# A change to a kernel

A Trainium2 kernel in raw Bass. Each change is traced through the code before it is run; then its result is given, and at the end why.

## The inputs

The reference program's inputs, by name, type and shape:

~~~text
L0_attn_resid_pre: float32 [2, 1024, 256]
L0_attn_W_Q: float32 [16, 256, 128]
L0_attn_W_K: float32 [16, 256, 128]
L0_attn_W_V: float32 [16, 256, 128]
L0_attn_W_O: float32 [16, 128, 256]
L0_attn_b_Q: float32 [16, 128]
L0_attn_b_K: float32 [16, 128]
L0_attn_b_V: float32 [16, 128]
L0_attn_b_O: float32 [256]
L0_ffn_lut: float32 [16]
L0_ffn_gate_idx: int32 [688, 256]
L0_ffn_up_idx: int32 [688, 256]
L0_ffn_down_idx: int32 [256, 688]
L1_attn_W_in: float32 [256, 768]
L1_attn_b_in: float32 [768]
L1_attn_W_out: float32 [256, 256]
L1_attn_b_out: float32 [256]
L1_attn_gamma: float32 [256]
L1_attn_beta: float32 [256]
L1_ffn_w_fc: float32 [640, 256]
L1_ffn_w_proj: float32 [256, 640]
~~~

## The kernel

This version passes the check below. Parts that the changes do not touch are left out, as marked.

~~~python
from contextlib import ExitStack
import concourse.bass as bass
from concourse import mybir
F32 = mybir.dt.float32
F32R = mybir.dt.float32r
I32 = mybir.dt.int32
ALU = mybir.AluOpType
ACT = mybir.ActivationFunctionType
AX = mybir.AxisListType
P = 128
B, S, D = 2, 1024, 256
T = B * S // P
KT = D // P
H, DH = 16, 128
CH = 512
# ... lines 16 to 18 left out
IT = 6
# ... lines 20 to 22 left out
HID = 640
HT = HID // P
# ... lines 25 to 38 left out
def wait(eng, sem, value):
    if not isinstance(value, int) or value > 0:
        eng.wait_ge(sem, value)
def split_products(pe, out, parts, **flags):
    n = len(parts)
    for i, (whi, wlo, xhi, xlo) in enumerate(parts):
        pe.matmul(out, whi, xhi, start=(i == 0), stop=False, **flags)
        pe.matmul(out, whi, xlo, start=False, stop=False, **flags)
        last = pe.matmul(out, wlo, xhi, start=False, stop=(i == n - 1), **flags)
    return last
def front_block(nc, x, idx, lut, b_o, ident_d, acc, xt_hi, xt_lo, ident):
    G = 4
    TG = T // G
    WG = KT * INTER
    WCOLS = 2 * WG + IT * D
    with ExitStack() as ctx:
        def sb(name, shape, dt=F32):
            return ctx.enter_context(nc.sbuf_tensor(name, shape, dt))
        def pb(name, shape):
            return ctx.enter_context(nc.psum_tensor(name, shape, F32))
# ... lines 59 to 65 left out
        xn = sb("f_xn", [P, T, D])
# ... lines 67 to 76 left out
        h32 = sb("f_h32", [P, 2, CH])
        ht_hi = sb("f_ht_hi", [P, IT, CH], F32R)
        ht_lo = sb("f_ht_lo", [P, IT, CH], F32R)
# ... lines 80 to 88 left out
        var_done = sem("f_var_done")
        std_done = sem("f_std_done")
        rstd_done = sem("f_rstd_done")
# ... lines 92 to 105 left out
        h_done = sem("f_h_done")
# ... lines 107 to 123 left out
        def _(act):
# ... lines 125 to 136 left out
            def candidates(m):
# ... lines 138 to 144 left out
                for j in range(LUT // 2):
                    act.activation(candidate(m, j, cols), bit[:, m % 2, 0, 0:cols], ACT.Identity,
                                   bias=lut_sb[:, 2 * j:2 * j + 1],
                                   scale=dlut[:, j:j + 1]).then_inc(cand_done, 1)
# ... lines 149 to 189 left out
        def _(dve):
# ... lines 191 to 204 left out
            for g in range(G):
                ts = range(g * TG, (g + 1) * TG)
                dve.wait_ge(x_in[g], 16)
                for t in ts:
                    last = dve.bn_stats(stats[:, t, :], acc[:, t, :])
                last.then_inc(stats_done, 1)
                dve.wait_ge(stats_done, 2 * g + 1)
                for t in ts:
                    last = dve.bn_aggr(mv[:, t, :], stats[:, t, :])
# ... lines 214 to 217 left out
            for g in range(G):
# ... lines 219 to 222 left out
                for t in range(g * TG, (g + 1) * TG):
                    last = dve.tensor_scalar(xn[:, t, :], acc[:, t, :], mv[:, t, 0:1], rstd[:, t:t + 1],
# ... lines 225 to 261 left out
        def _(pe):
            pe.wait_ge(ident_in, 16)
            for n in range(G * KT):
# ... lines 265 to 268 left out
                for t in range(TG):
                    last = pe.transpose(gate[n % 2][:, t * P:(t + 1) * P],
# ... lines 271 to 278 left out
            def down_products(c, i):
                m = ISIZE[i]
                pe.wait_ge(hlo_done, c * IT + i + 1)
                for t in range(TG):
# ... lines 283 to 286 left out
                    last = pe.matmul(o, lo, wd_hi[0:m, i, :], start=False, stop=(i == IT - 1))
# ... lines 288 to 305 left out
def heads_block(nc, w_qkv, w_o, tri_d, cos_d, sin_d, rec_rows, acc, xt_hi, xt_lo, ident):
# ... lines 307 to 321 left out
    with ExitStack() as ctx:
# ... lines 323 to 354 left out
        scores = [ctx.enter_context(nc.psum_tensor(f"a_scores{i}", [P, S], F32)) for i in range(2)]
# ... lines 356 to 380 left out
        tr_done = sem("a_tr_done")
# ... lines 382 to 390 left out
        out_done = sem("a_out_done")
# ... lines 392 to 464 left out
        def _(act):
# ... lines 466 to 477 left out
            def slot(u):
# ... lines 479 to 487 left out
                def exp(w, t):
                    act.wait_ge(nmax_done, w.count(8, t + 1))
                    r = e[:, t % 4, 0:(t + 1) * P]
                    act.activation(r, r, ACT.Exp, bias=nmax[:, w.batch, t:t + 1],
                                   scale=1.0).then_inc(exp_done, 1)
# ... lines 493 to 517 left out
                def z_upper(c):
# ... lines 519 to 522 left out
                    act.activation(z_hi[:, c * CH:(c + 1) * CH], z[:, c, :], ACT.Copy).then_inc(zhi_done, 1)
                for j in range(QT):
# ... lines 525 to 541 left out
                    if u.exists() and u.o % 2 and j == 1:
                        act.wait_ge(raw_o_in, u.head() * 16 + 16)
                        if (v_ + -1).exists():
                            act.wait_ge(out_done, (v_ + -1).count(4, 4))
                        act.activation(wo_hi[:, :], raw_o[:, :], ACT.Copy).then_inc(wohi_done, 1)
# ... lines 547 to 563 left out
        def _(pool):
            def weights_lo(a, b, done):
                pool.wait_ge(whi_done, done)
                pool.tensor_tensor(w_lo[:, a:b, :, :],
                                   raw[:, a * MQKV:b * MQKV].rearrange("p (m k n) -> p m k n", m=b - a, k=KT),
                                   w_hi[:, a:b, :, :].bitcast(F32), ALU.subtract).then_inc(wlo_done, 1)
            def slot(u):
                n, v_ = u + 1, u + -1
                def mask(w, j):
                    pool.wait_ge(sign_done, w.count(8, j + 1))
                    d = g[:, j % 4, j * P:(j + 1) * P]
                    pool.tensor_tensor(d, d, tri[:, :], ALU.mult).then_inc(mask_done, 1)
                def mult(w, t):
                    pool.wait_ge(exp_done, w.count(8, t + 1))
                    a = g[:, t % 4, 0:(t + 1) * P]
                    pool.tensor_tensor(a, a, e[:, t % 4, 0:(t + 1) * P], ALU.mult).then_inc(mult_done, 1)
                def rotation_sum(m):
                    pool.wait_ge(rot_done, n.count(4, m + 1))
                    pool.tensor_tensor(rot_a[:, m % 2, :], rot_a[:, m % 2, :], rot_b[:, m % 2, :],
                                       ALU.add).then_inc(rotsum_done, 1)
                def qk_lower(m):
# ... lines 585 to 587 left out
                    pool.tensor_tensor(qk_lo[:, n.batch, mat, r], rot_a[:, m % 2, :],
                                       qk_hi[:, n.batch, mat, r].bitcast(F32),
                                       ALU.subtract).then_inc(qklo_done, 1)
                for j in range(QT):
# ... lines 592 to 601 left out
                    if u.exists() and u.o % 2 and j == 1:
                        pool.wait_ge(wohi_done, u.head() + 1)
                        pool.tensor_tensor(wo_lo[:, :], raw_o[:, :], wo_hi[:, :].bitcast(F32),
                                           ALU.subtract).then_inc(wolo_done, 1)
# ... lines 606 to 623 left out
        def _(dve):
            def slot(u):
                n, v_ = u + 1, u + -1
                def magnitudes(j):
# ... lines 628 to 631 left out
                    dve.tensor_tensor_reduce(e[:, j % 4, 0:(j + 1) * P], scores[j % 2][:, 0:(j + 1) * P],
                                             g[:, j % 4, 0:(j + 1) * P], SCALE, 0.0, ALU.mult, ALU.max,
                                             top[:, u.batch, j:j + 1]).wait_op(tables_in, 32, "sem-ge").then_inc(max_done, 1)
                    dve.wait_ge(max_done, u.count(8, j + 1))
                    dve.tensor_scalar(nmax[:, u.batch, j:j + 1], top[:, u.batch, j:j + 1], -1.0, None,
                                      ALU.mult).then_inc(nmax_done, 1)
                def rotate(m):
                    mat, c = (KMAT, QMAT)[m % 2], m // 2
                    dve.wait_ge(proj_done, n.count(6, m + 1))
                    dve.wait_ge(whi_done, n.head() * 2 + 2)
                    if m >= 2:
                        dve.wait_ge(qklo_done, n.count(4, m - 1))
                    elif u.exists():
                        dve.wait_ge(qklo_done, u.count(4, m + 3))
                    ps = place(u, "proj", 1, m)
                    r = slice(c * CH, (c + 1) * CH)
                    dve.scalar_tensor_tensor(out=rot_a[:, m % 2, :], in0=ps[:, :], scalar=bias[:, mat:mat + 1],
                                             in1=cos[:, r], op0=ALU.add, op1=ALU.mult)
                    for a, b in ((0, 64), (64, 0)):
                        last = dve.scalar_tensor_tensor(
                            out=rot_b[b:b + 64, m % 2, :], in0=ps[a:a + 64, :],
                            scalar=bias[a:a + 64, mat:mat + 1], in1=sin[a:a + 64, r],
                            op0=ALU.add, op1=ALU.mult)
                    last.then_inc(rot_done, 1)
                def weights_t(d, t):
                    w = u + d
                    half, col = t // 4, t % 4 * P
                    for job in range(TJ[t], TJ[t + 1]):
                        a = 4 * (job - TJ[t])
                        b = min(a + 4, t + 1)
                        dve.wait_ge(tr_done, w.count(12, job + 1))
                        if job == TJ[t] and (w + -1).exists():
                            dve.wait_ge(pv_done, (w + -1).count(2, half + 1))
                        src = place(u, "tr", d, job)[:, 0:(b - a) * P].rearrange("p (k n) -> p k n", n=P)
                        dve.tensor_copy(wt[half][:, a:b, col:col + P], src).then_inc(wt_done, 1)
                def reciprocals(w, c):
                    dve.wait_ge(sum_done, w.count(8, 4 * c + 4))
                    dve.tensor_scalar(den_eps[:, c, :], den[:, w.batch, 4 * c:4 * c + 4], 1e-6, None,
                                      ALU.add).then_inc(dene_done, 1)
# ... lines 671 to 674 left out
                    dve.reciprocal(rec[:, c, :], den_eps[:, c, :]).then_inc(rec_done, 1)
                def normalise(slot_, d, c):
                    w = u + -1
                    dve.wait_ge(pv_done, w.count(2, c + 1))
                    dve.wait_ge(rec_in[c], w.count(16, 16))
                    if (w + -1).exists():
                        dve.wait_ge(zlo_done, (w + -1).count(2, c + 1))
                    dve.tensor_tensor(z[:, c, :], place(slot_, "pv", d, c)[:, :], rec_bc[:, c, :],
                                      ALU.mult).then_inc(z_done, 1)
                def z_lower(c):
                    dve.wait_ge(zhi_done, v_.count(2, c + 1))
                    r = slice(c * CH, (c + 1) * CH)
                    dve.tensor_tensor(z_lo[:, r], z[:, c, :], z_hi[:, r].bitcast(F32),
                                      ALU.subtract).then_inc(zlo_done, 1)
                def add_out(q):
                    dve.wait_ge(out_done, v_.count(4, q + 1))
                    if (v_ + -1).exists():
                        dve.wait_ge(acc_done, (v_ + -1).count(4, q + 1))
                    t = acc[:, v_.batch * QT + 2 * q:v_.batch * QT + 2 * q + 2, :]
                    dve.tensor_tensor(t, t, place(u, "out", -1, q)[:, :].rearrange("p (t n) -> p t n", t=2),
                                      ALU.add).then_inc(acc_done, 1)
                for j in range(QT):
                    if n.exists() and 1 <= j <= 4:
                        rotate(j - 1)
# ... lines 699 to 703 left out
                    if v_.exists():
                        if j == 0:
                            normalise(v_, 0, 0)
# ... lines 707 to 712 left out
                        if j == 4:
                            normalise(u, -1, 1)
# ... lines 715 to 734 left out
        def _(pe):
            def slot(u):
                n, v_ = u + 1, u + -1
                def score(w, j):
# ... lines 739 to 741 left out
                    q = slice(j * P, (j + 1) * P)
                    q_hi, q_lo = qk_hi[:, w.batch, QMAT, q], qk_lo[:, w.batch, QMAT, q]
                    for a in range(0, (j + 1) * P, CH):
                        r = slice(a, min(a + CH, (j + 1) * P))
                        last = split_products(pe, scores[j % 2][:, r],
                                              [(q_hi, q_lo, qk_hi[:, w.batch, KMAT, r],
                                                qk_lo[:, w.batch, KMAT, r])])
                    last.then_inc(scores_done, 1)
                def project(m):
# ... lines 751 to 754 left out
                    r = slice(n.batch * S + c * CH, n.batch * S + (c + 1) * CH)
                    split_products(pe, bank[:, :],
                                   [(w_hi[:, mat, kt, :], w_lo[:, mat, kt, :], xt_hi[:, kt, r], xt_lo[:, kt, r])
                                    for kt in range(KT)]).then_inc(proj_done, 1)
                def transposes(d, t):
                    pe.wait_ge(mult_done, (u + d).count(8, t + 1))
                    for job in range(TJ[t], TJ[t + 1]):
                        a = 4 * (job - TJ[t])
                        bank = take_bank(pe, u, "tr", d, job)
                        for k in range(a, min(a + 4, t + 1)):
                            last = pe.transpose(bank[:, (k - a) * P:(k - a + 1) * P],
                                                g[:, t % 4, k * P:(k + 1) * P], ident[:, :])
                        last.then_inc(tr_done, 1)
                def value_product(d, c, part):
# ... lines 769 to 775 left out
                    for k in range(4 * part, 4 * part + 4):
                        a = max(k - 4 * c, 0) * P
                        last = pe.matmul(bank[:, a:CH], v[:, w.batch, k, :], wt[c][:, k, a:CH],
                                         start=(k == 0), stop=(k == 4 * c + 3))
                    if part == c:
                        last.then_inc(pv_done, 1)
                def values_transpose(c):
                    pe.wait_ge(vt_done, n.count(2, c + 1))
                    bank = take_bank(pe, u, "vtr", 1, c)
                    for k in range(4):
                        last = pe.transpose(bank[:, k * P:(k + 1) * P], vt[:, c, k * P:(k + 1) * P],
                                            ident[:, :])
                    last.then_inc(vtr_done, 1)
                def output(q):
# ... lines 790 to 792 left out
                    for i in range(2):
                        r = slice((2 * q + i) * P, (2 * q + i + 1) * P)
# ... lines 795 to 797 left out
                        last = pe.matmul(o, z_lo[:, r], wo_hi[:, :], start=False, stop=True)
                    last.then_inc(out_done, 1)
# ... lines 800 to 831 left out
def back_block(nc, w_in_d, b_q_d, b_kv_d, w_out_d, b_out_d, gb_d, w_fc_d, w_proj_d, cos_d, sin_d, out,
               acc, xt_hi, xt_lo, ident):
    G = 4
    TG = T // G
    TB = S // P
    R = D // 4
    NW = HID * D
    with ExitStack() as ctx:
        def sb(name, shape, dt=F32):
            return ctx.enter_context(nc.sbuf_tensor(name, shape, dt))
        def pb(name, shape):
            return ctx.enter_context(nc.psum_tensor(name, shape, F32))
        def sem(name):
            return ctx.enter_context(nc.semaphore(name))
        stats = sb("b_stats", [P, 2, T, 6])
        mv = sb("b_mv", [P, 2, T, 2])
        veps = sb("b_veps", [P, 2, T])
        std = sb("b_std", [P, 2, T])
        rstd = sb("b_rstd", [P, 2, T])
        xn = sb("b_xn", [P, T, D])
# ... lines 852 to 854 left out
        w_in = sb("b_w_in", [P, KT * 3 * D])
        w_in_hi = sb("b_w_in_hi", [P, KT, 3 * D], F32R)
        w_in_lo = sb("b_w_in_lo", [P, KT, 3 * D], F32R)
        gb = sb("b_gb", [P, 2 * KT])
        b_q = sb("b_b_q", [P, KT])
        b_kv = sb("b_b_kv", [P, 2 * D])
        b_out = sb("b_b_out", [P, D])
        kv = sb("b_kv", [P, TB, 2 * D])
        rot = sb("b_rot", [P, 2, 2, TB, R])
        cos = sb("b_cos", [P, TB, R])
        sin = sb("b_sin", [P, TB, R])
        squares = sb("b_squares", [P, 2, TB])
        norms = sb("b_norms", [P, 2, TB])
        normp = sb("b_normp", [P, TB])
        inv = sb("b_inv", [P, TB])
        a_col = sb("b_a_col", [P, KT])
        w_out = sb("b_w_out", [P, KT, D])
        w_a = sb("b_w_a", [P, KT, D])
        w_a_hi = sb("b_w_a_hi", [P, KT, D], F32R)
        w_a_lo = sb("b_w_a_lo", [P, KT, D], F32R)
        w_raw = sb("b_w_raw", [P, 2, HT * D])
        w_ter = sb("b_w_ter", [P, 2, HT * D], F32R)
        wsum = sb("b_wsum", [P, 2])
        wmean = sb("b_wmean", [P, 2])
        thr = sb("b_thr", [P, 2])
        nthr = sb("b_nthr", [P, 2])
        ones = sb("b_ones", [P, P])
        r32 = sb("b_r32", [P, 2, CH])
        h32 = sb("b_h32", [P, 2, CH])
        ht_hi = sb("b_ht_hi", [P, HT, CH], F32R)
        ht_lo = sb("b_ht_lo", [P, HT, CH], F32R)
        trb = [pb(f"b_tr{i}", [P, CH]) for i in range(2)]
        kvb = [pb(f"b_kvb{i}", [P, CH]) for i in range(2)]
        qb = [pb(f"b_qb{i}", [P, CH]) for i in range(2)]
        small = pb("b_small", [P, CH])
        w_in_in = sem("b_w_in_in")
        small_in = sem("b_small_in")
        w_raw_in = sem("b_w_raw_in")
        stat = sem("b_stat")
        var_done = sem("b_var_done")
        std_done = sem("b_std_done")
        rstd_done = sem("b_rstd_done")
        norm1 = sem("b_norm1")
        norm2 = sem("b_norm2")
        res_done = sem("b_res_done")
        tr_done = sem("b_tr_done")
        shift_done = sem("b_shift_done")
        thi_done = sem("b_thi_done")
        tlo_done = sem("b_tlo_done")
        wih_done = sem("b_wih_done")
        wil_done = sem("b_wil_done")
        ones_done = sem("b_ones_done")
        wsum_done = sem("b_wsum_done")
        wtot_done = sem("b_wtot_done")
        wmean_done = sem("b_wmean_done")
        tern = sem("b_tern")
        kv_proj = sem("b_kv_proj")
        kv_done = sem("b_kv_done")
        sq_done = sem("b_sq_done")
        norms_done = sem("b_norms_done")
        inv_done = sem("b_inv_done")
        rotk = sem("b_rotk")
        rotv = sem("b_rotv")
        prod_done = sem("b_prod_done")
        a_done = sem("b_a_done")
        acol_done = sem("b_acol_done")
        wa_done = sem("b_wa_done")
        wah_done = sem("b_wah_done")
        wal_done = sem("b_wal_done")
        q_proj = sem("b_q_proj")
        q_done = sem("b_q_done")
        qh_done = sem("b_qh_done")
        ql_done = sem("b_ql_done")
        fc_done = sem("b_fc_done")
        relu_done = sem("b_relu_done")
        h_done = sem("b_h_done")
        hh_done = sem("b_hh_done")
        hl_done = sem("b_hl_done")
        y_done = sem("b_y_done")
        out_done = sem("b_out_done")
# ... lines 935 to 942 stand in the diff
            eng.tensor_tensor(re, re, sin[:, :, :], ALU.mult).then_inc(done, 1)
            eng.wait_ge(done, base + 2)
            eng.tensor_tensor(im, im, cos[:, :, :], ALU.mult).then_inc(done, 1)
            eng.wait_ge(done, base + 4)
            eng.tensor_tensor(im, im, re, ALU.add).then_inc(done, 1)
            eng.wait_ge(done, base + 5)
            eng.tensor_tensor(re, rot[:, m, 0, :, :], rot[:, m, 1, :, :], ALU.subtract).then_inc(done, 1)
        @block.sync
        def _(sp):
            sp.dma_start(w_raw[:, 0, :], w_fc_d).then_inc(w_raw_in, 16)
            sp.dma_start(w_raw[:, 1, :], w_proj_d).then_inc(w_raw_in, 16)
            sp.dma_start(w_in[:, :], w_in_d).then_inc(w_in_in, 16)
            sp.dma_start(gb[:, :], gb_d).then_inc(small_in, 16)
            sp.dma_start(b_q[:, :], b_q_d).then_inc(small_in, 16)
            sp.dma_start(b_kv[:, :], b_kv_d[0, :].partition_broadcast(P)).then_inc(small_in, 16)
            sp.dma_start(b_out[:, :], b_out_d[0, :].partition_broadcast(P)).then_inc(small_in, 16)
            sp.dma_start(cos[:, :, :], cos_d).then_inc(small_in, 16)
            sp.dma_start(sin[:, :, :], sin_d).then_inc(small_in, 16)
            sp.dma_start(w_out[:, :, :], w_out_d).then_inc(small_in, 16)
            for g in range(G):
                sp.wait_ge(out_done, 2 * g + 2)
# ... lines 964 to 1001 stand in the diff
                act.wait_ge(wa_done, 2 * (b + 1))
                if b:
                    act.wait_ge(y_done, 4)
                act.activation(w_a_hi[:, :, :], w_a[:, :, :], ACT.Copy).then_inc(wah_done, 1)
            for g in range(G):
                for t in range(g * TG, (g + 1) * TG):
                    act.wait_ge(kv_done, t + 1)
# ... lines 1009 to 1015 stand in the diff
                    act.wait_ge(q_proj, n + 1)
                    if n >= 2:
                        act.wait_ge(ql_done, n - 1)
                    act.activation(yt[:, half, :], qb[half][:, :], ACT.Identity,
                                   bias=b_q[:, half:half + 1]).then_inc(q_done, 1)
                    act.wait_ge(q_done, n + 1)
                    act.wait_ge(q_proj, KT * (g + 1))
                    act.activation(yt_hi[:, half, g * CH:(g + 1) * CH], yt[:, half, :],
# ... lines 1024 to 1047 stand in the diff
            pool.wait_ge(wih_done, 1)
            pool.tensor_tensor(w_in_lo[:, :, :], w_in[:, :].rearrange("p (k n) -> p k n", k=KT),
                               w_in_hi[:, :, :].bitcast(F32), ALU.subtract).then_inc(wil_done, 1)
            pool.wait_ge(small_in, SMALL)
            for g in range(G):
                t = acc[:, g * TG:(g + 1) * TG, :]
                pool.wait_ge(norm1, g + 1)
                pool.tensor_tensor(t, t, xn[:, g * TG:(g + 1) * TG, :], ALU.add).then_inc(res_done, 1)
                pool.wait_ge(res_done, 2 * g + 1)
                pool.tensor_tensor(t, t, b_out[:, :].unsqueeze(1).to_broadcast([P, TG, D]),
# ... lines 1058 to 1064 stand in the diff
                                   ALU.subtract).then_inc(wal_done, 1)
                for n in range(2 * HT * b, 2 * HT * (b + 1)):
                    pool.wait_ge(hh_done, n + 1)
                    pool.tensor_tensor(ht_lo[:, n % HT, :], h32[:, n % 2, :],
                                       ht_hi[:, n % HT, :].bitcast(F32), ALU.subtract).then_inc(hl_done, 1)
        @block.vector
# ... lines 1071 to 1077 stand in the diff
                dve.wait_ge(stat, base + 1)
                for t in ts:
                    last = dve.bn_aggr(mv[:, which, t, :], stats[:, which, t, :])
                last.then_inc(stat, 1)
                dve.wait_ge(stat, base + 2)
# ... lines 1083 to 1098 stand in the diff
                    dve.tensor_tensor(xt_lo[:, kt, r], trb[n % 2][:, :], xt_hi[:, kt, r].bitcast(F32),
                                      ALU.subtract).then_inc(tlo_done, 1)
                else:
                    dve.tensor_tensor(yt_lo[:, kt, r], yt[:, kt, :], yt_hi[:, kt, r].bitcast(F32),
# ... lines 1103 to 1134 stand in the diff
                                  ALU.add).then_inc(acol_done, 1)
                dve.wait_ge(acol_done, b + 1)
                if b:
                    dve.wait_ge(wal_done, b)
# ... lines 1139 to 1150 stand in the diff
                    dve.wait_ge(qh_done, n + 1)
# ... lines 1152 to 1200 stand in the diff
                            last = pe.transpose(trb[n % 2][:, t * P:(t + 1) * P],
                                                xn[:, g * TG + t, kt * P:(kt + 1) * P], ident[:, :])
                        last.then_inc(tr_done, 1)
            def column_gate(b):
                pe.wait_ge(prod_done, b + 1)
                pe.wait_ge(inv_done, 2 * b + 2)
                if b == 0:
                    pe.wait_ge(wmean_done, 1)
# ... lines 1209 to 1220 stand in the diff
                    r = slice(t * P, (t + 1) * P)
                    split_products(pe, kvb[t % 2][:, :],
                                   [(yt_hi[:, kt, r], yt_lo[:, kt, r], w_in_hi[:, kt, D:3 * D],
                                     w_in_lo[:, kt, D:3 * D]) for kt in range(KT)]).then_inc(kv_proj, 1)
                for half in range(KT):
                    n = KT * g + half
                    if n >= 2:
                        pe.wait_ge(q_done, n - 1)
                    r, c = slice(g * CH, (g + 1) * CH), slice(half * P, (half + 1) * P)
# ... lines 1230 to 1256 stand in the diff
                    for i in range(2):
                        t = 2 * k + i
                        o = kvb[k][:, i * D:(i + 1) * D]
                        r = slice(g * CH + t * P, g * CH + (t + 1) * P)
                        for half in range(KT):
# ... lines 1262 to 1273 stand in the diff
    with ExitStack() as ctx:
        def sb(name, shape, dt=F32):
            return ctx.enter_context(nc.sbuf_tensor(name, shape, dt))
        acc = sb("acc", [P, T, D])
        xt_hi = sb("xt_hi", [P, KT, B * S], F32R)
        xt_lo = sb("xt_lo", [P, KT, B * S], F32R)
        ident = sb("ident", [P, P])
        front_block(nc, x, idx, lut, b_o, ident_d, acc, xt_hi, xt_lo, ident)
        heads_block(nc, w_qkv, w_o, tri_d, cos_t, sin_t, rec_rows, acc, xt_hi, xt_lo, ident)
        back_block(nc, w_in, b_q, b_kv, w_out, b_out, gb, w_fc, w_proj, cos_r, sin_r, out,
                   acc, xt_hi, xt_lo, ident)
def kernel(**inputs):
    import numpy as _np
    import concourse.bacc as _bacc
    from concourse import mybir as _mybir
    from concourse.bass_utils import run_bass_kernel_spmd as _run
    f32 = _np.float32
    a = {k: _np.asarray(v) for k, v in inputs.items()}
    def even_odd(w):
        return _np.concatenate([w[..., 0::2], w[..., 1::2]], -1)
    def even_odd_half(w):
        n = w.shape[-1] // 2
        return _np.concatenate([even_odd(w[..., :n]), w[..., n:]], -1)
    def tiles(w):
        return w.reshape(-1, P, w.shape[-1]).transpose(1, 0, 2).reshape(P, -1)
    w3 = _np.stack([even_odd(a["L0_attn_W_K"]), even_odd(a["L0_attn_W_Q"]), a["L0_attn_W_V"]], 1)
    b3 = _np.stack([even_odd(a["L0_attn_b_K"]), even_odd(a["L0_attn_b_Q"]), a["L0_attn_b_V"]], 2)
    w3 = w3.reshape(H, 3, KT, P, DH).transpose(0, 3, 1, 2, 4).reshape(H, P, 3 * KT * DH)
    w_qkv = _np.pad(_np.concatenate([w3, b3], -1), ((0, 1), (0, 0), (0, 0)))
    down = _np.zeros((IT, P, D), a["L0_ffn_down_idx"].dtype)
    for i in range(IT):
        down[i, :ISIZE[i]] = a["L0_ffn_down_idx"].T[IOFF[i]:IOFF[i] + ISIZE[i]]
    idx = _np.concatenate([tiles(a["L0_ffn_gate_idx"].T), tiles(a["L0_ffn_up_idx"].T),
                           down.transpose(1, 0, 2).reshape(P, -1)], 1)
    w_in = a["L1_attn_W_in"]
    w_in = _np.concatenate([even_odd_half(w_in[:, i * D:(i + 1) * D]) for i in range(3)], 1)
    b_in = _np.concatenate([even_odd_half(a["L1_attn_b_in"][i * D:(i + 1) * D]) for i in range(3)])
    w_out = even_odd_half(a["L1_attn_W_out"].T).T
# ... lines 1312 to 1314 left out
    arrays = {
# ... lines 1316 to 1321 left out
        "w_in": tiles(w_in),
        "b_q": b_in[:D].reshape(KT, P).T,
        "b_kv": b_in[D:].reshape(1, 2 * D),
        "w_out": w_out.reshape(KT, P, D).transpose(1, 0, 2),
        "b_out": a["L1_attn_b_out"].reshape(1, D),
        "gb": _np.concatenate([a["L1_attn_gamma"].reshape(KT, P).T, a["L1_attn_beta"].reshape(KT, P).T], 1),
        "w_fc": tiles(a["L1_ffn_w_fc"].T),
        "w_proj": tiles(a["L1_ffn_w_proj"].T),
        "ident": _np.eye(P, dtype=f32),
        "tri": _np.tril(_np.ones((P, P), f32)),
        "cos_t": _np.concatenate([cos.T, cos.T], 0),
        "sin_t": _np.concatenate([sin.T, -sin.T], 0),
# ... lines 1334 to 1345 left out
~~~

## The check

Each version is built for the chip and then run in the instruction-level simulator with its race detector on. The run must end, and the outputs must be finite and agree with the reference within bounds. A version can fail by a data race, a semaphore race, a deadlock, NaN or inf, wrong values, a read of memory that it has not written, or a refusal by the build. The simulator fills memory that was never written with NaN and refuses most reads of bytes that still belong to an earlier tile.

## Change 1, to the kernel above

~~~diff
--- before.py
+++ after.py
@@ -935,8 +935,11 @@
         stored = sem("b_stored")
         block = ctx.enter_context(nc.Block())
         out_v = out.rearrange("(g t p) d -> g p t d", p=P, t=TG)
-        def rotate(eng, m, done, base):
-            re, im = kv[:, :, m * D:m * D + R], kv[:, :, m * D + R:m * D + 2 * R]
+        kvs = [kv, xn[:, :, :].rearrange("p (t two) d -> p t (two d)", two=2)]
+        def rotate(eng, m, done, b):
+            re, im = (kvs[b][:, :, m * D + i * R:m * D + (i + 1) * R] for i in (0, 1))
+            base = 6 * b
+            wait(eng, done, base)
             eng.tensor_tensor(rot[:, m, 0, :, :], re, cos[:, :, :], ALU.mult).then_inc(done, 1)
             eng.tensor_tensor(rot[:, m, 1, :, :], im, sin[:, :, :], ALU.mult).then_inc(done, 1)
             eng.wait_ge(done, base + 1)
@@ -964,38 +967,41 @@
                 sp.dma_start(out_v[g], acc[:, g * TG:(g + 1) * TG, :]).then_inc(stored, 16)
             sp.wait_ge(stored, 16 * G)
         SMALL = 16 * 7
+        fcb = trb + qb
         @block.scalar
         def _(act):
             def roots(which, g):
-                act.wait_ge(var_done, 2 * g + which + 1)
+                act.wait_ge(var_done, G * which + g + 1)
                 s = slice(g * TG, (g + 1) * TG)
                 act.activation(std[:, which, s], veps[:, which, s], ACT.Sqrt).then_inc(std_done, 1)
             def upper(which, g, kt):
-                n = 4 * g + 2 * which + kt
+                n = KT * (G * which + g) + kt
                 r = slice(g * CH, (g + 1) * CH)
                 act.wait_ge(tr_done, n + 1)
                 if which == 0:
                     act.activation(xt_hi[:, kt, r], trb[n % 2][:, :], ACT.Copy).then_inc(thi_done, 1)
                     return
-                if n >= 4:
-                    act.wait_ge(tlo_done, n - 3)
+                if g:
+                    act.wait_ge(tlo_done, n - KT + 1)
                 act.activation(yt[:, kt, :], trb[n % 2][:, :], ACT.Identity, bias=gb[:, KT + kt:KT + kt + 1],
                                scale=gb[:, kt:kt + 1]).then_inc(shift_done, 1)
                 act.wait_ge(shift_done, KT * g + kt + 1)
                 act.activation(yt_hi[:, kt, r], yt[:, kt, :], ACT.Copy).then_inc(thi_done, 1)
+            for g in range(G):
+                roots(0, g)
+            act.wait_ge(w_in_in, 16)
+            act.activation(w_in_hi[:, :, :], w_in[:, :].rearrange("p (k n) -> p k n", k=KT),
+                           ACT.Copy).then_inc(wih_done, 1)
+            for g in range(G):
+                for kt in range(KT):
+                    upper(0, g, kt)
+                roots(1, g)
             act.wait_ge(w_raw_in, 32)
             for m in range(2):
                 act.activation(ht_hi[:, :, :].rearrange("p a b -> p (a b)")[:, m * HT * D:(m + 1) * HT * D],
                                w_raw[:, m, :], ACT.Abs, accum_out=wsum[:, m:m + 1]).then_inc(wsum_done, 1)
-            act.wait_ge(w_in_in, 16)
-            act.activation(w_in_hi[:, :, :], w_in[:, :].rearrange("p (k n) -> p k n", k=KT),
-                           ACT.Copy).then_inc(wih_done, 1)
             act.wait_ge(small_in, SMALL)
             for g in range(G):
-                roots(0, g)
-                for kt in range(KT):
-                    upper(0, g, kt)
-                roots(1, g)
                 for kt in range(KT):
                     upper(1, g, kt)
             def weights_a_hi(b):
@@ -1009,7 +1015,7 @@
                     for m in range(2):
                         if t or m:
                             act.wait_ge(sq_done, 2 * t + m)
-                        act.activation(small[:, D:2 * D], kv[:, t % TB, m * D:(m + 1) * D], ACT.Square,
+                        act.activation(small[:, D:2 * D], kvs[t // TB][:, t % TB, m * D:(m + 1) * D], ACT.Square,
                                        accum_out=squares[:, m, t % TB:t % TB + 1]).then_inc(sq_done, 1)
                 for half in range(KT):
                     n = KT * g + half
@@ -1024,24 +1030,28 @@
                                    ACT.Copy).then_inc(qh_done, 1)
                 if g % 2:
                     act.wait_ge(sq_done, 2 * (g + 1) * TG)
+                    wait(act, inv_done, g // 2)
                     act.activation(norms[:, :, :], squares[:, :, :], ACT.Sqrt).then_inc(norms_done, 1)
                 if g == 3:
                     weights_a_hi(0)
-            for g in range(G):
-                for i in range(HT):
-                    n = HT * g + i
-                    act.wait_ge(fc_done, n + 1)
-                    act.wait_ge(wmean_done, 1)
-                    if n >= 2:
-                        act.wait_ge(h_done, n - 1)
-                    act.activation(r32[:, n % 2, :], trb[n % 2][:, :], ACT.Relu,
-                                   scale=wmean[:, 0:1]).then_inc(relu_done, 1)
-                    act.wait_ge(h_done, n + 1)
-                    if g:
-                        act.wait_ge(y_done, 2 * g)
-                    act.activation(ht_hi[:, i, :], h32[:, n % 2, :], ACT.Copy).then_inc(hh_done, 1)
-                if g == 1:
+            def relu(n):
+                act.wait_ge(fc_done, n + 1)
+                act.wait_ge(wmean_done, 1)
+                if n >= 2:
+                    act.wait_ge(h_done, n - 1)
+                act.activation(r32[:, n % 2, :], fcb[n % 4][:, :], ACT.Relu,
+                               scale=wmean[:, 0:1]).then_inc(relu_done, 1)
+            def hidden_upper(n):
+                act.wait_ge(h_done, n + 1)
+                wait(act, y_done, 2 * (n // HT))
+                act.activation(ht_hi[:, n % HT, :], h32[:, n % 2, :], ACT.Copy).then_inc(hh_done, 1)
+            relu(0)
+            for n in range(G * HT):
+                if n + 1 < G * HT:
+                    relu(n + 1)
+                if n == 2 * HT:
                     weights_a_hi(1)
+                hidden_upper(n)
         @block.gpsimd
         def _(pool):
             pool.memset(ones[:, :], 1.0).then_inc(ones_done, 1)
@@ -1058,7 +1068,7 @@
                                    ALU.add).then_inc(res_done, 1)
             for b in range(B):
                 pool.wait_ge(sq_done, 2 * TB * (b + 1))
-                rotate(pool, 1, rotv, 6 * b)
+                rotate(pool, 1, rotv, b)
             for b in range(B):
                 pool.wait_ge(wah_done, b + 1)
                 pool.tensor_tensor(w_a_lo[:, :, :], w_a[:, :, :], w_a_hi[:, :, :].bitcast(F32),
@@ -1071,7 +1081,7 @@
         def _(dve):
             def statistics(which, g, src):
                 ts = range(g * TG, (g + 1) * TG)
-                base = 4 * g + 2 * which
+                base = 2 * (G * which + g)
                 for t in ts:
                     last = dve.bn_stats(stats[:, which, t, :], src[:, t, :])
                 last.then_inc(stat, 1)
@@ -1083,16 +1093,17 @@
                 s = slice(g * TG, (g + 1) * TG)
                 dve.tensor_scalar(veps[:, which, s], mv[:, which, s, 1], EPS, None,
                                   ALU.add).then_inc(var_done, 1)
-                dve.wait_ge(std_done, 2 * g + which + 1)
+            def normalise(which, g, src, done):
+                s = slice(g * TG, (g + 1) * TG)
+                dve.wait_ge(std_done, G * which + g + 1)
                 dve.reciprocal(rstd[:, which, s], std[:, which, s]).then_inc(rstd_done, 1)
-                dve.wait_ge(rstd_done, 2 * g + which + 1)
-            def normalise(which, g, src, done):
+                dve.wait_ge(rstd_done, G * which + g + 1)
                 for t in range(g * TG, (g + 1) * TG):
                     last = dve.tensor_scalar(xn[:, t, :], src[:, t, :], mv[:, which, t, 0:1],
                                              rstd[:, which, t:t + 1], ALU.subtract, ALU.mult)
                 last.then_inc(done, 1)
             def lower(which, g, kt):
-                n = 4 * g + 2 * which + kt
+                n = KT * (G * which + g) + kt
                 r = slice(g * CH, (g + 1) * CH)
                 dve.wait_ge(thi_done, n + 1)
                 if which == 0:
@@ -1103,32 +1114,38 @@
                                       ALU.subtract).then_inc(tlo_done, 1)
             for g in range(G):
                 statistics(0, g, acc)
+            for g in range(G):
                 normalise(0, g, acc, norm1)
+            for g in range(G):
                 dve.wait_ge(norm1, g + 1)
                 statistics(1, g, xn)
                 for kt in range(KT):
                     lower(0, g, kt)
+            for g in range(G):
                 dve.wait_ge(res_done, 2 * g + 1)
                 normalise(1, g, xn, norm2)
-                for kt in range(KT):
-                    lower(1, g, kt)
-            dve.wait_ge(wtot_done, 1)
-            dve.tensor_scalar(wmean[:, :], small[:, 0:2], 1.0 / NW, 1e-5, ALU.mult,
-                              ALU.max).then_inc(wmean_done, 1)
-            dve.wait_ge(wmean_done, 1)
-            dve.tensor_scalar(thr[:, :], wmean[:, :], 0.7, None, ALU.mult)
-            dve.tensor_scalar(nthr[:, :], wmean[:, :], -0.7, None, ALU.mult).then_inc(tern, 1)
-            dve.wait_ge(tern, 1)
-            neg = ht_lo[:, :, :].rearrange("p a b -> p (a b)")
-            for m in range(2):
-                s = slice(m * HT * D, (m + 1) * HT * D)
-                dve.tensor_scalar(neg[:, s], w_raw[:, m, :], nthr[:, m:m + 1], None,
-                                  ALU.is_lt).then_inc(tern, 1)
-                dve.wait_ge(tern, 2 * m + 2)
-                dve.scalar_tensor_tensor(out=w_ter[:, m, :], in0=w_raw[:, m, :], scalar=thr[:, m:m + 1],
-                                         in1=neg[:, s].bitcast(F32), op0=ALU.is_gt,
-                                         op1=ALU.subtract).then_inc(tern, 1)
-            dve.wait_ge(small_in, SMALL)
+                if g:
+                    for kt in range(KT):
+                        lower(1, g - 1, kt)
+            for kt in range(KT):
+                lower(1, G - 1, kt)
+            def ternary_weights():
+                dve.wait_ge(wtot_done, 1)
+                dve.tensor_scalar(wmean[:, :], small[:, 0:2], 1.0 / NW, 1e-5, ALU.mult,
+                                  ALU.max).then_inc(wmean_done, 1)
+                dve.wait_ge(wmean_done, 1)
+                dve.tensor_scalar(thr[:, :], wmean[:, :], 0.7, None, ALU.mult)
+                dve.tensor_scalar(nthr[:, :], wmean[:, :], -0.7, None, ALU.mult).then_inc(tern, 1)
+                dve.wait_ge(tern, 1)
+                neg = ht_lo[:, :, :].rearrange("p a b -> p (a b)")
+                for m in range(2):
+                    s = slice(m * HT * D, (m + 1) * HT * D)
+                    dve.tensor_scalar(neg[:, s], w_raw[:, m, :], nthr[:, m:m + 1], None,
+                                      ALU.is_lt).then_inc(tern, 1)
+                    dve.wait_ge(tern, 2 * m + 2)
+                    dve.scalar_tensor_tensor(out=w_ter[:, m, :], in0=w_raw[:, m, :], scalar=thr[:, m:m + 1],
+                                             in1=neg[:, s].bitcast(F32), op0=ALU.is_gt,
+                                             op1=ALU.subtract).then_inc(tern, 1)
             def gated_weights(b):
                 dve.wait_ge(a_done, b + 1)
                 dve.tensor_scalar(a_col[:, :], small[:, 4 + KT * b:4 + KT * (b + 1)], 0.5, 0.5, ALU.mult,
@@ -1139,12 +1156,26 @@
                 for half in range(KT):
                     dve.tensor_scalar(w_a[:, half, :], w_out[:, half, :], a_col[:, half:half + 1], None,
                                       ALU.mult).then_inc(wa_done, 1)
+            def inverse_norms(b):
+                dve.wait_ge(norms_done, b + 1)
+                wait(dve, a_done, b)
+                dve.tensor_tensor(normp[:, :], norms[:, 0, :], norms[:, 1, :],
+                                  ALU.mult).then_inc(inv_done, 1)
+                dve.wait_ge(inv_done, 2 * b + 1)
+                dve.reciprocal(inv[:, :], normp[:, :]).then_inc(inv_done, 1)
+            def products(b):
+                dve.wait_ge(rotv, 6 * b + 6)
+                dve.wait_ge(rotk, 6 * b + 6)
+                dve.tensor_tensor(kvs[b][:, :, 0:D], kvs[b][:, :, 0:D], kvs[b][:, :, D:2 * D],
+                                  ALU.mult).then_inc(prod_done, 1)
+            dve.wait_ge(small_in, SMALL)
             for g in range(G):
                 if g == 2:
-                    dve.wait_ge(a_done, 1)
+                    dve.wait_ge(tr_done, 2 * KT * G)
+                    dve.wait_ge(res_done, 2 * G)
                 for t in range(g * TG, (g + 1) * TG):
                     dve.wait_ge(kv_proj, t + 1)
-                    dve.tensor_tensor(kv[:, t % TB, :], kvb[t % 2][:, :], b_kv[:, :],
+                    dve.tensor_tensor(kvs[t // TB][:, t % TB, :], kvb[t % 2][:, :], b_kv[:, :],
                                       ALU.add).then_inc(kv_done, 1)
                 for half in range(KT):
                     n = KT * g + half
@@ -1152,49 +1183,48 @@
                     r = slice(g * CH, (g + 1) * CH)
                     dve.tensor_tensor(yt_lo[:, half, r], yt[:, half, :], yt_hi[:, half, r].bitcast(F32),
                                       ALU.subtract).then_inc(ql_done, 1)
+                if g == 0:
+                    ternary_weights()
                 if g % 2:
-                    b = g // 2
-                    dve.wait_ge(sq_done, 2 * TB * (b + 1))
-                    rotate(dve, 0, rotk, 6 * b)
-                    dve.wait_ge(norms_done, b + 1)
-                    dve.tensor_tensor(normp[:, :], norms[:, 0, :], norms[:, 1, :],
-                                      ALU.mult).then_inc(inv_done, 1)
-                    dve.wait_ge(inv_done, 2 * b + 1)
-                    dve.reciprocal(inv[:, :], normp[:, :]).then_inc(inv_done, 1)
-                    dve.wait_ge(rotv, 6 * b + 6)
-                    dve.wait_ge(rotk, 6 * b + 6)
-                    dve.tensor_tensor(kv[:, :, 0:D], kv[:, :, 0:D], kv[:, :, D:2 * D],
-                                      ALU.mult).then_inc(prod_done, 1)
-                    if b == 0:
-                        gated_weights(0)
-            for g in range(G):
-                for i in range(HT):
-                    n = HT * g + i
-                    dve.wait_ge(relu_done, n + 1)
-                    if n >= 2:
-                        dve.wait_ge(hl_done, n - 1)
-                    dve.scalar_tensor_tensor(out=h32[:, n % 2, :], in0=r32[:, n % 2, :],
-                                             scalar=wmean[:, 1:2], in1=r32[:, n % 2, :],
-                                             op0=ALU.mult, op1=ALU.mult).then_inc(h_done, 1)
-                if g == 0:
+                    dve.wait_ge(sq_done, 2 * TB * (g // 2 + 1))
+                    rotate(dve, 0, rotk, g // 2)
+                if g == 1:
+                    inverse_norms(0)
+                if g == 2:
+                    products(0)
+            gated_weights(0)
+            inverse_norms(1)
+            def hidden(n):
+                dve.wait_ge(relu_done, n + 1)
+                if n >= 2:
+                    dve.wait_ge(hl_done, n - 1)
+                dve.scalar_tensor_tensor(out=h32[:, n % 2, :], in0=r32[:, n % 2, :],
+                                         scalar=wmean[:, 1:2], in1=r32[:, n % 2, :],
+                                         op0=ALU.mult, op1=ALU.mult).then_inc(h_done, 1)
+            def add_output(n):
+                dve.wait_ge(y_done, n + 1)
+                dve.wait_ge(res_done, 2 * G)
+                t = acc[:, 2 * n:2 * n + 2, :]
+                dve.tensor_tensor(t, t, kvb[n % 2][:, :].rearrange("p (t n) -> p t n", t=2),
+                                  ALU.add).then_inc(out_done, 1)
+            for n in range(G * HT):
+                if n == HT:
+                    products(1)
+                if n == 2 * HT:
                     gated_weights(1)
-                for k in range(2):
-                    n = 2 * g + k
-                    dve.wait_ge(y_done, n + 1)
-                    dve.wait_ge(res_done, 2 * G)
-                    t = acc[:, 2 * n:2 * n + 2, :]
-                    dve.tensor_tensor(t, t, kvb[k][:, :].rearrange("p (t n) -> p t n", t=2),
-                                      ALU.add).then_inc(out_done, 1)
+                hidden(n)
+                if n >= HT and n % HT == 1:
+                    for k in range(2):
+                        add_output(2 * (n // HT - 1) + k)
+            for k in range(2):
+                add_output(2 * (G - 1) + k)
         @block.tensor
         def _(pe):
-            pe.wait_ge(ones_done, 1)
-            pe.wait_ge(wsum_done, 2)
-            pe.matmul(small[:, 0:2], ones[:, :], wsum[:, :], start=True, stop=True).then_inc(wtot_done, 1)
-            for g in range(G):
-                for which, done in ((0, norm1), (1, norm2)):
+            for which, done in ((0, norm1), (1, norm2)):
+                for g in range(G):
                     pe.wait_ge(done, g + 1)
                     for kt in range(KT):
-                        n = 4 * g + 2 * which + kt
+                        n = KT * (G * which + g) + kt
                         if n >= 2:
                             pe.wait_ge(tlo_done, n - 1)
                         for t in range(TG):
@@ -1209,12 +1239,12 @@
                 for half in range(KT):
                     for t in range(TB):
                         last = pe.matmul(small[:, 4 + KT * b + half:5 + KT * b + half],
-                                         kv[:, t, half * P:(half + 1) * P], inv[:, t:t + 1],
+                                         kvs[b][:, t, half * P:(half + 1) * P], inv[:, t:t + 1],
                                          start=(t == 0), stop=(t == TB - 1))
                 last.then_inc(a_done, 1)
             pe.wait_ge(wil_done, 1)
             for g in range(G):
-                pe.wait_ge(tlo_done, 4 * g + 4)
+                pe.wait_ge(tlo_done, KT * (G + g + 1))
                 for t in range(g * TG, (g + 1) * TG):
                     if t >= 2:
                         pe.wait_ge(kv_done, t - 1)
@@ -1230,27 +1260,27 @@
                     split_products(pe, qb[half][:, :],
                                    [(w_in_hi[:, kt, c], w_in_lo[:, kt, c], yt_hi[:, kt, r], yt_lo[:, kt, r])
                                     for kt in range(KT)]).then_inc(q_proj, 1)
-                if g % 2:
-                    column_gate(g // 2)
+                if g == 0:
+                    pe.wait_ge(ones_done, 1)
+                    pe.wait_ge(wsum_done, 2)
+                    pe.matmul(small[:, 0:2], ones[:, :], wsum[:, :], start=True,
+                              stop=True).then_inc(wtot_done, 1)
             w_fc = w_ter[:, 0, :].rearrange("p (k n) -> p k n", k=KT)
             w_proj = w_ter[:, 1, :].rearrange("p (k n) -> p k n", k=HT)
-            pe.wait_ge(tern, 5)
-            pe.wait_ge(kv_done, T)
-            for g in range(G):
+            def hidden(n):
+                g, i = n // HT, n % HT
                 r = slice(g * CH, (g + 1) * CH)
-                for i in range(HT):
-                    n = HT * g + i
-                    if n >= 2:
-                        pe.wait_ge(relu_done, n - 1)
-                    for kt in range(KT):
-                        w = w_fc[:, kt, i * P:(i + 1) * P]
-                        pe.matmul(trb[n % 2][:, :], w, xt_hi[:, kt, r], start=(kt == 0), stop=False)
-                        last = pe.matmul(trb[n % 2][:, :], w, xt_lo[:, kt, r], start=False,
-                                         stop=(kt == KT - 1))
-                    last.then_inc(fc_done, 1)
+                if n >= 4:
+                    pe.wait_ge(relu_done, n - 3)
+                for kt in range(KT):
+                    w = w_fc[:, kt, i * P:(i + 1) * P]
+                    pe.matmul(fcb[n % 4][:, :], w, xt_hi[:, kt, r], start=(kt == 0), stop=False)
+                    last = pe.matmul(fcb[n % 4][:, :], w, xt_lo[:, kt, r], start=False,
+                                     stop=(kt == KT - 1))
+                last.then_inc(fc_done, 1)
+            def outputs(g):
                 pe.wait_ge(wal_done, g // 2 + 1)
                 pe.wait_ge(ql_done, KT * (g + 1))
-                pe.wait_ge(hl_done, HT * (g + 1))
                 for k in range(2):
                     if g:
                         pe.wait_ge(out_done, 2 * g + k - 1)
@@ -1262,12 +1292,29 @@
                             pe.matmul(o, yt_hi[:, half, r], w_a_hi[:, half, :], start=(half == 0), stop=False)
                             pe.matmul(o, yt_hi[:, half, r], w_a_lo[:, half, :], start=False, stop=False)
                             pe.matmul(o, yt_lo[:, half, r], w_a_hi[:, half, :], start=False, stop=False)
+                        if t == 0:
+                            pe.wait_ge(hl_done, HT * (g + 1))
                         for j in range(HT):
                             s = slice(t * P, (t + 1) * P)
                             pe.matmul(o, ht_hi[:, j, s], w_proj[:, j, :], start=False, stop=False)
                             last = pe.matmul(o, ht_lo[:, j, s], w_proj[:, j, :], start=False,
                                              stop=(j == HT - 1))
                     last.then_inc(y_done, 1)
+            pe.wait_ge(tern, 5)
+            pe.wait_ge(kv_done, T)
+            pe.wait_ge(q_done, KT * G)
+            column_gate(0)
+            for n in range(HT):
+                hidden(n)
+            for g in range(G):
+                if g + 1 < G:
+                    for i in range(HT - 1):
+                        hidden(HT * (g + 1) + i)
+                outputs(g)
+                if g + 1 < G:
+                    hidden(HT * (g + 1) + HT - 1)
+                if g == 0:
+                    column_gate(1)
 def build(nc, x, w_qkv, w_o, b_o, lut, idx, w_in, b_q, b_kv, w_out, b_out, gb, w_fc, w_proj,
           ident_d, tri_d, cos_t, sin_t, cos_r, sin_r, out):
     rec_rows = nc.dram_tensor("rec_rows", [2, CH], F32, kind="Internal").ap()
~~~

### Trace

1. Hunks in diff order.
   - `kvs` makes `xn` the batch-1 kv buffer, and `rotate` takes `b` and waits for `6 * b`.
   - `fcb = trb + qb` gives four hidden banks.
   - ACT: norm phases are regrouped, with `n = KT * (G * which + g) + kt`; the Abs sums move later; squares read `kvs[t // TB]`; `norms` gains an `inv_done` wait; `relu` runs one trip ahead.
   - Pool: only the `rotate` argument changes.
   - DVE: `statistics`/`normalise` are split; `ternary_weights` moves after kv group 0; the `a_done` wait at g == 2 becomes `tr_done` and `res_done` waits; `inverse_norms`, `products` and `add_output` are moved.
   - PE: transposes are regrouped; the `wtot_done` matmul moves after group 0's q products; the column gates move; `hidden` runs ahead of `outputs`.

2. Does the renumbering agree across engines? PE counts n = 0..7 for which = 0 and 8..15 for which = 1. ACT issues `upper(0, ...)` for all g and then `upper(1, ...)`; DVE issues lowers in the same order. At n = 2 PE waits `tlo_done` 1, so `trb[0]` is free; at n = 10 it waits 9; at n = 15 it waits 14. The `stat` bases run 0, 2, 4, 6, 8, ..., 14, and `std_done` runs 1..8. For `yt`, `upper(1, 1, 0)` has n = 10 and waits `n - KT + 1` = 9, the lower of n = 8. The counts agree.

3. Can the norm phases lock up? After `upper(0, 0, *)` ACT waits `var_done` 5 in `roots(1, 0)`; DVE issues `statistics(1, 0, xn)` before `lower(0, 0, kt)`, so it arrives. `normalise(1, g)` overwrites `xn` only after `res_done` 2g+1 (Pool's read) and after all which = 0 lowers, which follow the transposes. `lower(1, g-1)` needs norm2 of g-1 only, already issued. There is no cycle.

4. Is `xn` free when it becomes `kvs[1]`? Its view is [128, 8, 512] from [128, 16, 256], the same shape as `kv`. At g == 2 DVE waits `tr_done` 2·2·4 = 16, all transposes, and `res_done` 8, all Pool adds. DVE's own writes come earlier and are covered by `norm2` and the transposes. No other engine reads `xn`, and those two waits close it.

5. Without the `a_done` wait at g == 2, are `squares` and `norms` still ordered? Does ACT's t = 8 square overwrite `squares` while the Sqrt reads it? `act.wait_ge(kv_done, 9)` follows DVE's `inverse_norms(0)`, which waited `norms_done` 1. For `norms`, `wait(act, inv_done, 1)` at g == 3 covers DVE's read. `inv` is rewritten after `wait(dve, a_done, 1)`. `rot` for b = 1 is guarded by `wait(eng, done, 6)`, and one rotate makes six increments. All are ordered.

6. Hidden pipeline. `fcb[2]` is `qb[0]`: `pe.wait_ge(q_done, KT * G)` precedes it, and `tlo_done` 16 frees `trb`. `hidden(4)` waits `relu_done` 1, bank 0's reader. PE issues hidden 0..4, then 5..8, then `outputs(0)`. `hidden(8)` needs `relu_done` 5, which ACT issues at n = 3. `hl_done` 5 needs `hidden_upper(4)`, after `relu(5)`, whose `fc_done` 6 is already issued. `hidden_upper(5)` waits `y_done` 2. DVE issues `hidden(6)` before `add_output(0)`, and `relu(6)` precedes `hidden_upper(5)`.

7. Middle and last trips. `gated_weights(1)` at n = 10 waits `a_done` 2; PE's `column_gate(1)` follows `hidden(9)` and needs `prod_done` 2, from DVE at n = 5. `weights_a_hi(1)` waits `y_done` 4 after `relu(11)`, while `outputs(1)` needs only `hl_done` 10 and `out_done` 1 and 2. For g = 3 the `out_done` waits are 5 and 6, given at n = 16. The tail adds 6 and 7 make eight, which SP's last wait needs. No deadlock appears.

8. Bank `small`. It is [P, 512] fp32, one 2 KiB bank. PE writes `small[:, 0:2]` (totals) and columns 4..7 (gates); ACT writes `small[:, D:2 * D]` in every Square; DVE reads columns 0..7. Previously the totals matmul and its DVE read preceded every kv add, hence every Square. Now it stands after group 0's q products.

9. What orders that matmul against the Squares of t = 0..3? PE's waits by then are `tlo_done` 10, `kv_done` 1 and 2 (for t = 2 and 3), none for q because `if n >= 2` is false for n = 0 and 1, then `ones_done` and `wsum_done` 2. `wsum_done` comes from the Abs activations, before the Squares in ACT's order. No wait names `sq_done`, `q_done` or `qh_done`. In the other direction, ACT's Squares wait only `kv_done` 1..4 and `sq_done`; neither follows `wtot_done`, since DVE issues those four kv adds before `ternary_weights`.

10. Are the bytes disjoint, and does that settle it? Columns 0..1 and 256..511 are disjoint, but both instructions cover 128 partitions of one bank. The Trainium skill's PSUM page says that two engines on one bank and quadrant collide even at disjoint columns, a TensorE write against a ScalarE write included, and that guarding goes by bank and quadrant. The code observes this rule itself: `column_gate(0)` has `pe.wait_ge(wmean_done, 1)`, holding a write of columns 4..5 behind DVE's read of columns 0..1.

11. Can they meet in time? Eight Squares, serialised by `sq_done`, trail the kv adds, while PE runs 12 q matmuls after the fourth kv projection. The two spans are of similar size, and nothing forbids overlap.

12. Remaining accesses of `small`. DVE's read of columns 0..1 follows `qh_done` 2, which ACT issues after the four Squares; Square t = 4 follows `kv_done` 5, after that read. `column_gate(0)` follows `q_done` 8, after all Squares in ACT's FIFO. `column_gate(1)` follows `wal_done` 1 in `outputs(0)`, after DVE's read of columns 4..5. Only the totals matmul is loose.

13. Weighing: counts, reuse of `xn` and the pipeline hold. The fault met first would be PE's write of `small[:, 0:2]` unordered with ACT's Square writes of the same bank. Values would otherwise be right, since the columns differ. The forecast is a data race of the bank-conflict kind; the remaining doubt is whether disjoint columns are reported.

Verdict before the run: it fails with a data race (chance of passing: 30 in 100).

### Result

The version failed with a data race.

~~~text
PsumBankConflict: PSUM bank conflict (core 0): PE WRITE(b_small) and the earlier Activation WRITE(b_small) both use PSUM bank 6, partitions 0-31, and nothing orders them: the earlier instruction is Activation instruction #1362 and engine PE is only synchronized with Activation instructions through #1359.
Prior Instruction I-4895 : ACT Activation wait:S[b_sq_done]>=2 out=[dt.float32@b_small_set+256:[[512, 128], [1, 256]], dt.float32@b_squares_set+1:[[16, 128], [1, 1]]] in=[dt.float32@b_kv_set+512:[[4096, 128], [1, 256]], 0, 1, 0] func=ActivationFunctionType.Square  update:S[b_sq_done]++1
Current Instruction I-5756 :  PE Matmult wait:S[b_wsum_done]>=2 out=[dt.float32@b_small_set:[[512, 128], [1, 2]]] in=[dt.float32@b_wsum_set:[[2, 128], [1, 2]], dt.float32@b_ones_set:[[128, 128], [1, 128]]] start_tensor_calc=True stop_tensor_calc=True tile_size=(128, 128) tile_position=(0, 0)  update:S[b_wtot_done]++1
~~~

## Trying a fix

Steps 8 to 10 found this: I-5756 is the totals matmul, I-4895 (Activation #1362) the t = 1, m = 0 Square; PE knows Activation only through #1359. PE must wait for group 0's eight Squares; `sq_done` 8 names them, while later Squares already follow `wtot_done`.

~~~diff
--- before.py
+++ after.py
@@ -1264,4 +1264,5 @@
                     pe.wait_ge(ones_done, 1)
                     pe.wait_ge(wsum_done, 2)
+                    pe.wait_ge(sq_done, 2 * TG)
                     pe.matmul(small[:, 0:2], ones[:, :], wsum[:, :], start=True,
                               stop=True).then_inc(wtot_done, 1)
~~~

Squares t = 0..3 make eight `sq_done` increments and need only `kv_done` 1..4, already fed by PE's earlier projections, so the wait ends. Square t = 4 waits `kv_done` 5, which DVE gives after `ternary_weights` and hence `wtot_done`, so the other side holds too. The gate matmuls follow `q_done` 8. The remaining risk is a second fault later in the regrouped hidden pipeline; the counts there look sound. Chance of passing: 87 in 100.

The patched version passed the check.

The run confirms that the matmul was the one loose access of `small`; the patched version was not run on a chip. The patch cures the fault: bank order is real. It gives up the overlap of the matmul, and PE's later work, with group 0's Squares. "need only `kv_done` 1..4" is false: every Square but the first waits for `sq_done` too. By the code, issuing the matmul before group 0's kv projections would also serve; that was not run.

## Why change 1 failed

The deciding rule is on the PSUM page of the Trainium skill: one bank and quadrant collide even at disjoint columns. Before the change, DVE waited for `wtot_done` ahead of any kv add, and each Square waits for `kv_done`, so every Square followed the matmul. By that page an overlap on chip raises `PSUM_COLLISION`, status 1004, with the ACT write mostly dropped; not run.

The trace in hindsight. The forecast was right, and by the real cause. Steps 8 to 10 decided it.

Step 9 is incomplete where it says "PE's waits by then are `tlo_done` 10, `kv_done` 1 and 2": `pe.wait_ge(wil_done, 1)` also stands there, and the transposes have by then waited for `norm2` 4 and `tlo_done` 14. The first comes from Pool's subtraction after `wih_done`, and all of these come ahead of every Square, so the finding stands.

Step 12 miscounts where it says "after the four Squares": group 0 has eight, as step 11 says; the order it names holds. Step 8's "DVE reads columns 0..7" takes in columns 2 and 3, which DVE does not read; nothing rests on it. Step 7's "needs only `hl_done` 10 and `out_done` 1 and 2" leaves out `wal_done` 1 and `ql_done` 4, for which `outputs(1)` also waits; neither depends on `weights_a_hi(1)`, so no deadlock follows.

These counts hold on recount: `tlo_done` 2·(4+0+1) = 10, eight Squares, 12 q matmuls, six increments per `rotate`, `out_done` 5 and 6 for g = 3.

The result settles step 13's doubt whether disjoint columns are reported: they are. The patched version passed, so no second fault was hidden behind the first in this check.

To carry over. When a matmul is moved, list every access by another engine to its PSUM bank in the 32-partition quadrants it writes, scratch outputs at other columns included, and check that some chain of waits still orders each against it in one direction.
